# A change to a kernel

A Trainium2 kernel in raw Bass. Each change is traced through the code before it is run; then its result is given, and at the end why.

## The inputs

From the reference program:

~~~python
kernel_name = 'mk_adaln_ffn_d1_seqx_r8_3cc887'
~~~

The reference program's inputs, by name, type and shape:

~~~text
x: float32 [4, 256, 128]
cond_64: float32 [4, 64]
mask_BxS_bf1: bool [4, 256]
L0_cond_g_norm: float32 [128]
L0_cond_Wq: float32 [128, 1024]
L0_cond_Wkv: float32 [128, 128]
L0_cond_q_scale: float32 [64]
L0_cond_k_scale: float32 [64]
L0_cond_null_attn_bias: float32 [16]
L0_cond_w0: float32 [1, 128]
L0_cond_b0: float32 [128]
L0_cond_g0: float32 [128]
L0_cond_w1: float32 [128, 128]
L0_cond_b1: float32 [128]
L0_cond_g1: float32 [128]
L0_cond_w2: float32 [128, 16]
L0_cond_b2: float32 [16]
L0_cond_Wout: float32 [1024, 128]
L0_cond_g_out: float32 [128]
L0_ffn_n1_w: float32 [128]
L0_ffn_n2_w: float32 [128]
L0_ffn_wq: float32 [128, 128]
L0_ffn_wk: float32 [128, 128]
L0_ffn_wv: float32 [128, 128]
L0_ffn_wo: float32 [128, 128]
L0_ffn_qn_w: float32 [8]
L0_ffn_kn_w: float32 [8]
L0_ffn_gate_w: float32 [4, 128]
L0_ffn_e0_up: float32 [256, 128]
L0_ffn_e0_down: float32 [128, 256]
L0_ffn_e1_w1: float32 [256, 128]
L0_ffn_e1_w2: float32 [256, 128]
L0_ffn_e1_down: float32 [128, 256]
L0_ffn_e2_l1: float32 [256, 128]
L0_ffn_e2_l2: float32 [256, 256]
L0_ffn_e2_l3: float32 [256, 256]
L0_ffn_e2_l4: float32 [128, 256]
L0_ffn_e3_down: float32 [128, 128]
L0_ffn_e3_up: float32 [256, 128]
L0_ffn_e3_out: float32 [128, 256]
~~~

## The kernel

This version passes the check below. Parts that the changes do not touch are left out, as marked.

~~~python
from contextlib import ExitStack
import concourse.bass as bass
from concourse import mybir
F32 = mybir.dt.float32
BF16 = mybir.dt.bfloat16
U8 = mybir.dt.uint8
ALU = mybir.AluOpType
ACT = mybir.ActivationFunctionType
AX = mybir.AxisListType
P = 128
B, S, D = 4, 256, 128
T = S // P
H, DH = 16, 64
M = H // 2
HD = D // H
HID = 256
# ... lines 17 to 23 stand in the diff
GT = 3 * P
TW = GT + S
XS = 3 * P
EPS = 1.1920929e-07
FAR = 1e30
ROOM = 60.0
C_GN, C_N1, C_N2, C_QS, C_KS, C_NULL = range(6)
C_ALL = C_NULL + 1
# ... lines 32 to 39 left out
W_QKV = 0
W_O = W_QKV + 3 * D
# ... lines 42 to 51 left out
W_ALL = W_DN + E * 2 * DN
def adaln_ffn(nc, x_d, cols_d, rows_d, small_d, mask_d, wa_d, wb_d, out_d):
    with ExitStack() as ctx:
# ... lines 55 to 63 left out
        cols = sb("cols", [P, C_ALL])
# ... lines 65 to 69 left out
        wb = sb("wb", [P, W_ALL])
        ident = sb("ident", [P, P])
# ... lines 72 to 75 left out
        rms_eps = sb("rms_eps", [P, 4])
# ... lines 77 to 103 left out
        xc = sb("xc", [P, B * T, D])
# ... lines 105 to 108 left out
        keys_space = sb("keys_space", [P, 2 * B * S])
# ... lines 110 to 112 left out
        qt = sb("qt", [P, B, M, S])
# ... lines 114 to 135 left out
        sum_sq = sb("sum_sq", [P, 4])
        ve_rms = sb("ve_rms", [P, 4])
        rs_rms = sb("rs_rms", [P, 4])
        hT2 = sb("hT2", [P, 4 * D])
        s64 = sb("s64", [P, 4, 2 * H])
        v64 = sb("v64", [P, 4, 2 * H])
# ... lines 142 to 149 stand in the diff
        ident_bf = sb("ident_bf", [P, P], BF16)
        later_bf = sb("later_bf", [P, P], BF16)
        gain2 = sb("gain2", [P, HD])
        v2f = sb("v2f", [P, T, H, 32])
        o2s = keys_space[:, B * S:B * S + 1024].rearrange("p (g c) -> p g c", g=2)
        rz2 = sb("rz2", [P, T * 4, 4, 1])
        ao = sb("ao", [P, T, D])
        aoT = sb("aoT", [P, S])
# ... lines 158 to 174 left out
        banks = ps("banks", [P, 4096])
        sc = banks[:, 0:2048]
        oa = banks[:, 2048:3072]
        tm = banks[:, 3072:4096]
# ... lines 179 to 184 stand in the diff
            bias_top table_ready table_stored windows_loaded_0 windows_loaded_1 windows_copied bias_loaded
            x_parts x_stat x_var x_rstd xc_ready xt_done xb_ready kv_proj kv_raw kv_turned kvt_ready ksq_ready kss_raw kss_ready ksr_ready kinv_ready kn_ready
            k_turned kt_ready q_proj qsq_ready qss_raw qss_ready qinv_ready qn_ready q_turned qt_ready
            qk_chunk qk_x exp_done px_exp px_ready mult_done pv_done z_done o_evac
            zmax_done zinv_ready zinv_stored zinv_spread on_ready y_done y_parts y_stat y_var y_rstd y_norm x2_done
            r_stat r_var r_rstd h2_ready h2_turned hT2_ready qkv_done raw_ready sq2_ready s64_ready r64_ready qkn_ready
            v2_done sq_x_ready p3_dve
# ... lines 192 to 194 left out
            gate_exp res_part u_done u_act silu_a h1_ready down_done stored""".split()
# ... lines 196 to 199 left out
            return bass.AP(tensor=src.tensor, offset=src.offset + (2 * g + e) * S, ap=[[0, DH], [32 * S, 4], [1, S]])
        def tiles(a, b):
# ... lines 202 to 210 stand in the diff
            return a.rearrange("p (a c) -> p a c", a=n)
        @block.sync
        def _(sp):
            sp.dma_start(x[:], x_d.rearrange("(n p) d -> p n d", p=P)).then_inc(s["ld_x"], 16)
            sp.dma_start(rows[:], bass.AP(tensor=rows_d.tensor, offset=0, ap=[[0, P], [1, R_ALL]])).then_inc(s["ld_rows"], 16)
            sp.dma_start(cols[:], cols_d).then_inc(s["ld_cols"], 16)
# ... lines 217 to 219 left out
            sp.dma_start(wb[:], wb_d).then_inc(s["ld_wb"], 16)
# ... lines 221 to 245 left out
            with sp.Fori(0, B) as b:
                sp.wait_ge(s["res_part"], T * E * (b + 1))
                sp.dma_start(out_d.rearrange("(b n p) d -> p b n d", p=P, n=T)[:, b], tiles(x, b)).then_inc(s["stored"], 16)
            sp.wait_ge(s["stored"], 16 * B)
        @block.gpsimd
        def _(pool):
# ... lines 252 to 272 left out
            def rstd(var, eps, ve_, out, ready, done, count, base):
                pool.wait_ge(ready, base + 1)
                pool.tensor_tensor(ve_, var, eps[:, 0:var.shape[1]], ALU.add).then_inc(count, 1)
                pool.wait_ge(count, base + 1)
                pool.tensor_tensor(out, ve_, minus_half[:, 0:var.shape[1]], ALU.pow).then_inc(done, 1)
# ... lines 278 to 300 left out
            def normalised(b):
                pool.wait_ge(s["zinv_spread"], 64 * (b + 1))
                pool.wait_ge(s["o_evac"], 2 * (b + 1))
                pool.tensor_tensor(ob[b % 2][:], ob[b % 2][:], spread[:], ALU.mult).then_inc(s["on_ready"], 1)
            def rstd_of_y(b):
                rstd(mv[:, :, 1], ln_eps, ve[:], rs[:], s["y_stat"], s["y_rstd"], s["y_var"], b)
            pool.tensor_copy(ident_bf[:], ident[:])
# ... lines 308 to 337 stand in the diff
                pool.tensor_tensor(quarter(x, h), quarter(x, h), quarter(x2, h), ALU.add).then_inc(s["xs_ready"], 1)
        @block.scalar
        def _(act):
            nc_ = nc.scalar
            def bias_tanh(layer):
                act.wait_ge(s["bias_tanh_in"], layer + 1)
                nc_.activation(ht, hb, ACT.Tanh, scale=0.5).then_inc(s["bias_tanh"], 1)
            def bias_table():
                act.wait_ge(s["bias_top"], 1)
                nc_.activation(table[:, P - 1:P - 1 + S], mb[0:H, S:2 * S], ACT.Exp, bias=top[:, 3:4])
                nc_.activation(null_row, zeros[0:H, :], ACT.Exp, bias=top[:, 0:1]).then_inc(s["table_ready"], 1)
            def keys_values_raw(b):
                act.wait_ge(s["kv_proj"], b + 1)
                nc_.copy(kvs[:, b, 0:P - 1], zb[:, 0:P - 1])
                nc_.copy(kvs[:, b, P:KEYS], zb[:, P:KEYS]).then_inc(s["kv_raw"], 1)
            def keys_values_tokens(b):
                act.wait_ge(s["kv_turned"], b + 1)
                nc_.copy(kvt[:, b].rearrange("p t c -> p (t c)"), zb[:, 0:XS]).then_inc(s["kvt_ready"], 1)
            def key_norms():
                act.wait_ge(s["kvt_ready"], B)
                nc_.activation(ksq, kvt[:].rearrange("p b t c -> p (b t) c")[:, :, 0:DH], ACT.Square).then_inc(s["ksq_ready"], 1)
            def key_roots():
                nc_.preload_act_table(ACT.Sqrt)
                act.wait_ge(s["kss_ready"], 1)
                nc_.activation(ksr[:], kss[:], ACT.Sqrt).then_inc(s["ksr_ready"], 1)
            def keys_out(b):
                act.wait_ge(s["k_turned"], b + 1)
                at = 512 * (b % 2)
# ... lines 366 to 370 left out
            def query_squares(t):
# ... lines 372 to 374 left out
                nc_.activation(qsq[t % 2], slot(t).rearrange("p (h d) -> p h d", h=H), ACT.Square).then_inc(s["qsq_ready"], 1)
            def queries_out(t):
                act.wait_ge(s["q_turned"], t + 1)
                b, i = divmod(t, T)
                nc_.copy(qt[:, b, :, P * i:P * (i + 1)], halves(tm, M)).then_inc(s["qt_ready"], 1)
# ... lines 380 to 412 left out
                keys_out(b)
            queries_out(6)
# ... lines 415 to 431 stand in the diff
                if b:
                    act.wait_ge(s["z_done"], 2 * b - 1 + c // 3)
                k = c % 3 // 2
                nc_.activation(pb[c], sc[:, 1024 * (c % 2):1024 * (c % 2 + 1)], ACT.Exp,
                               bias=key_shift[:, b, k:k + 1]).then_inc(s["exp_done"], 1)
            def extra_weights(b):
# ... lines 438 to 440 left out
                nc_.activation(px[0:2], mb[0:2, 0:32].rearrange("p (e m q) -> p e m q", e=2, m=M), ACT.Exp,
                               bias=key_shift[0:2, b, 2:3]).then_inc(s["px_exp"], 1)
            def evacuate(b, g):
# ... lines 444 to 446 left out
                nc_.copy(ob[b % 2][:, 4 * g:4 * g + 4], halves(oa, 4)).then_inc(s["o_evac"], 1)
# ... lines 448 to 450 left out
            for b in range(B):
                weights(b, 2)
                weights(b, 3)
# ... lines 454 to 469 stand in the diff
                act.wait_ge(s["pv2_done"], 2 * b + g + 1)
                act.wait_ge(s["o2_turned"], b)
                nc_.copy(o2s[:, g], oa[:, 512 * g:512 * (g + 1)]).then_inc(s["o2_evac"], 1)
# ... lines 473 to 503 stand in the diff
                nc_.activation(out, src if width < 512 else halves(src, 2), func, scale=scale).then_inc(s["u_act"], 1)
# ... lines 505 to 519 left out
            nc_.activation(ga[2][:], lg[:], ACT.Exp).then_inc(s["gate_exp"], 1)
# ... lines 521 to 525 left out
        def _(dve):
# ... lines 527 to 541 left out
            def bias_norm(layer, gain):
# ... lines 543 to 546 left out
                v.tensor_tensor(hb, hb, row(gain)[:, None, :].to_broadcast([P, T, D]), ALU.mult).then_inc(s["bias_tanh_in"], 1)
            def bias_silu(layer):
                dve.wait_ge(s["bias_tanh"], layer + 1)
                v.scalar_tensor_tensor(hb, ht, 1.0, hb, ALU.add, ALU.mult).then_inc(s["bias_turn_in"], 1)
            def bias_transposed(layer):
                dve.wait_ge(s["bias_turned"], layer + 1)
                v.tensor_scalar(hT[:], mb[:, 0:S], 0.5, None, ALU.mult).then_inc(s["bias_hT"], 1)
            def transposed(h):
# ... lines 555 to 561 left out
                v.tensor_scalar(xb[:, T * h:T * (h + 1)], src, gain, None, ALU.mult).then_inc(s["xb_ready"], 1)
            def key_sums():
                dve.wait_ge(s["ksq_ready"], 1)
                part = kss[:].rearrange("p b t -> p (b t)")
                v.tensor_reduce(part[:, :, None], ksq, AX.X, ALU.add).then_inc(s["kss_raw"], 1)
                dve.wait_ge(s["kss_raw"], 1)
                v.tensor_scalar(part, part, 1e-24, None, ALU.max).then_inc(s["kss_ready"], 1)
            def keys_scaled():
                dve.wait_ge(s["ksr_ready"], 1)
                v.reciprocal(kin[:], ksr[:]).then_inc(s["kinv_ready"], 1)
                dve.wait_ge(s["kinv_ready"], 1)
                n = 3 * B
                v.tensor_tensor(kn, kvt[:].rearrange("p b t c -> p (b t) c")[:, :, None, 0:DH].to_broadcast([P, n, 2, DH]),
                                kin[:].rearrange("p b t -> p (b t)")[:, :, None, None].to_broadcast([P, n, 2, DH]), ALU.mult).then_inc(s["kn_ready"], 1)
            def query_sums(t):
                dve.wait_ge(s["qsq_ready"], t + 1)
                v.tensor_reduce(qss[:, t, :, None], qsq[t % 2], AX.X, ALU.add).then_inc(s["qss_raw"], 1)
# ... lines 579 to 617 left out
            def shifts():
# ... lines 619 to 630 left out
                v.tensor_scalar(key_shift[:], key_shift[:], shift1[:, 3:4], None, ALU.add).then_inc(s["shifts"], 1)
# ... lines 632 to 672 left out
            def square_sums(first, n, stat):
                part = x2[:, first:first + n]
                v.tensor_tensor(sq_x[:, 0:n], part, part, ALU.mult).then_inc(s["sq_x_ready"], 1)
                n_sq[0] += 1
                dve.wait_ge(s["sq_x_ready"], n_sq[0])
                v.tensor_reduce(sum_sq[:, 0:n, None], sq_x[:, 0:n], AX.X, ALU.add).then_inc(stat, 1)
            def over_rms(first, n, ready):
# ... lines 680 to 711 stand in the diff
                g, k = divmod(c, 3)
                dve.wait_ge(s["exp_done"], 6 * b + c + 1)
                if k < 2:
                    p, w = pb[c].rearrange("p (e m i) -> p e m i", e=2, m=2), eb0[:, :, 4 * g + 2 * k:4 * g + 2 * k + 2]
                else:
                    p, w = pb[c].rearrange("p (e m i) -> p e m i", e=2, m=4), eb1[:, :, 4 * g:4 * g + 4]
                v.tensor_tensor(p, p, w, ALU.mult).then_inc(s["mult_done"], 1)
            def weigh_extra(b):
                dve.wait_ge(s["px_exp"], b + 1)
                v.tensor_tensor(px[0:2], px[0:2], ebx[:], ALU.mult).then_inc(s["px_ready"], 1)
            def inverse_sums(b):
                dve.wait_ge(s["z_done"], 2 * b + 2)
                v.tensor_scalar(zmx[:], zb[:, 0:S], 1e-37, None, ALU.max).then_inc(s["zmax_done"], 1)
                dve.wait_ge(s["zmax_done"], b + 1)
                if b:
                    dve.wait_ge(s["zinv_stored"], 16 * b)
                v.reciprocal(zin[:], zmx[:]).then_inc(s["zinv_ready"], 1)
            def stats_y(b):
                dve.wait_ge(s["y_done"], b + 1)
                for t in range(T):
                    last = v.bn_stats(st[:, t], mb[:, S + D * t:S + D * (t + 1)])
                last.then_inc(s["y_parts"], 1)
                dve.wait_ge(s["consts"], 1)
                dve.wait_ge(s["y_parts"], b + 1)
                for t in range(T):
                    last = v.bn_aggr(mv[:, t], st[:, t])
                last.then_inc(s["y_stat"], 1)
            def scaled_y(b):
                dve.wait_ge(s["y_rstd"], b + 1)
                for t in range(T):
                    last = v.tensor_scalar(yn[:, t], mb[:, S + D * t:S + D * (t + 1)], mv[:, t, 0:1], rs[:, t:t + 1], ALU.subtract, ALU.mult)
                last.then_inc(s["y_norm"], 1)
                dve.wait_ge(s["y_norm"], b + 1)
                v.tensor_tensor(tiles(x2, b), yn[:], row(R_GO)[:, None, :].to_broadcast([P, T, D]), ALU.mult).then_inc(s["x2_done"], 1)
            def norm_y(b):
# ... lines 747 to 753 stand in the diff
                    ins.then_inc(s["part_done"], 1)
# ... lines 755 to 758 left out
                def times(a, n):
                    return a[:, :, None, :].to_broadcast([P, T * H, n, HD])
# ... lines 761 to 774 left out
                part(v.tensor_tensor(pq[:, :, 4], rest[:, 1], pq[:, :, 3], ALU.subtract))
# ... lines 776 to 811 stand in the diff
                for e in range(2):
                    r = slice(DH * e, DH * (e + 1))
                    last = v.tensor_copy(kT2[r, e, 4 * g:4 * g + 4], halves(turned_bf[r, 1024:2048], 4))
                last.then_inc(s["operands2_ready"], 1)
            def weighted_outputs(b):
                dve.wait_ge(s["o2_turned"], b + 1)
                view = tm.rearrange("p (n r k) -> p n r k", n=2 * 4, r=4)
                v.reciprocal(rz2[:], view[:, :, :, HD:HD + 1]).then_inc(s["p4_dve"], 1)
                dve.wait_ge(s["p4_dve"], b + 2)
                v.tensor_tensor(ao[:].rearrange("p t (g r d) -> p (t g) r d", g=4, r=4), view[:, :, :, 0:HD],
                                rz2[:].to_broadcast([P, 2 * 4, 4, HD]), ALU.mult).then_inc(s["ao_ready"], 1)
            def add_attention(b):
# ... lines 824 to 857 stand in the diff
                dve.wait_ge(s["f_rstd"], h + 1)
                over_rms(4 * h, 4, s["f_ready"])
                dve.wait_ge(s["f_turned"], h + 1)
                v.tensor_scalar(xfT[:, 2 * h:2 * h + 2], halves(turned, 2), cols[:, C_N2:C_N2 + 1], D ** 0.5, ALU.mult, ALU.mult).then_inc(s["xfT_ready"], 1)
                dve.wait_ge(s["gate_done"], h + 1)
                v.tensor_copy(quarter(lg, h), halves(logits, 4)).then_inc(s["lg_ready"], 1)
            def silu_expert(b):
                dve.wait_ge(s["u_act"], 7 * b + 5)
                v.scalar_tensor_tensor(si1, th1, 1.0, halves(sc[:, 0:512], 2), ALU.add, ALU.mult).then_inc(s["silu_a"], 1)
# ... lines 867 to 869 left out
                v.tensor_tensor(h1, si1, halves(sc[:, 512:1024], 2), ALU.mult).then_inc(s["h1_ready"], 1)
# ... lines 871 to 923 left out
        def _(pe):
            mm, turn = nc.tensor.matmul, nc.tensor.transpose
# ... lines 926 to 930 left out
            def keys_values(b):
# ... lines 932 to 934 left out
                mm(zb[:, 0:KEYS], wa[:, A_KV:A_KV + 2 * DH], xk[:, b], start=True, stop=True).then_inc(s["kv_proj"], 1)
# ... lines 936 to 1007 left out
            def scores(b, c):
                g, k = divmod(c, 3)
                if 6 * b + c < 2:
                    pe.wait_ge(s["qn_ready"], 2 * B - 1 + c)
                else:
                    pe.wait_ge(s["exp_done"], 6 * b + c - 1)
                for e in range(2):
                    r = slice(DH * e, DH * (e + 1))
                    if k < 2:
                        m0 = 4 * g + 2 * k
                        lhs, rhs = kT[r, b, 0:P], qt[r, b, m0:m0 + 2]
                    else:
                        lhs, rhs = kT[r, b, P:2 * P], qt[r, b, 4 * g:4 * g + 4, P:S]
                    out = sc[:, 1024 * (c % 2) + 512 * e:1024 * (c % 2) + 512 * (e + 1)]
                    last = mm(out.rearrange("p (m i) -> p m i", m=rhs.shape[1]), lhs, rhs, start=True, stop=True)
                last.then_inc(s["qk_chunk"], 1)
            def extra_scores(b):
                if b > 2:
                    pe.wait_ge(s["y_norm"], b - 2)
                elif b == 0:
                    pe.wait_ge(s["qt_ready"], 2 * B)
                for e in range(2):
                    last = mm(mb[0:2, 16 * e:16 * (e + 1)].rearrange("p (m q) -> p m q", q=2), kx[:, b, e],
                              qt[:, b, :, P - 1:S:P], start=True, stop=True)
                last.then_inc(s["qk_x"], 1)
            def values(b, g):
# ... lines 1034 to 1053 left out
            def sums(b, g):
                if g == 0 and b:
                    pe.wait_ge(s["zmax_done"], b)
# ... lines 1057 to 1072 left out
            def out_product(b):
                pe.wait_ge(s["on_ready"], b + 1)
                for t in range(T):
                    for m in range(M):
                        last = mm(mb[:, S + D * t:S + D * (t + 1)], ob[b % 2][:, m, P * t:P * (t + 1)],
# ... lines 1078 to 1097 stand in the diff
            scores(0, 0)
# ... lines 1099 to 1134 stand in the diff
                        for t in range(T):
# ... lines 1136 to 1154 stand in the diff
                for i in range(n):
                    m, e = divmod(8 * g + (4 * k if k < 2 else 0) + i, 2)
# ... lines 1157 to 1160 left out
                    mm(sc[:, at + wide * i:at + wide * (i + 1)], lhs, rhs, start=(i % (n // 2) == 0), stop=False, skip_group_check=True)
                for j in range(2):
                    bank = halves(sc[:, at + 512 * j:at + 512 * (j + 1)], n // 2)
                    last = mm(bank[:, :, 0:P], ident_bf[:], later_bf[:, None, :].to_broadcast([P, n // 2, P]), start=False, stop=True,
                              skip_group_check=True)
                last.then_inc(s["qk2_chunk"], 1)
            def values2(b, g):
# ... lines 1168 to 1174 stand in the diff
                        for r in range(4):
                            out = oa[32 * r:32 * (r + 1), 512 * g + S * k:512 * g + S * (k + 1)]
                            if part == 0:
                                rhs = pb[3 * g + k][:, S * r:S * (r + 1)]
                            else:
                                out, rhs = out[:, P:S], pb[3 * g + 2][:, P * (4 * k + r):P * (4 * k + r + 1)]
                            last = mm(out, v2f[:, part, 8 * g + 4 * k + r], rhs, start=(k == 0 and part == 0), stop=(part == 1),
# ... lines 1182 to 1190 stand in the diff
                        last = turn(tm[:, 512 * t + P * k:512 * t + P * (k + 1)], o2s[:, k // 2, S * (k % 2) + P * t:S * (k % 2) + P * (t + 1)], ident[:])
                last.then_inc(s["o2_turned"], 1)
            def turn_back(b):
                pe.wait_ge(s["ao_ready"], b + 1)
                for t in range(T):
                    last = turn(tm[:, P * t:P * (t + 1)], ao[:, t], ident[:])
                last.then_inc(s["ao_turned"], 1)
            def out_product2(b):
                pe.wait_ge(s["aoT_ready"], b + 1)
# ... lines 1200 to 1247 stand in the diff
                    last = turn(turned[:, D * t:D * (t + 1)], xc[:, 4 * h + t], ident[:])
                last.then_inc(s["f_turned"], 1)
                pe.wait_ge(s["xfT_ready"], h + 1)
                for t in range(4):
                    last = mm(logits[:, E * t:E * (t + 1)], xfT[:, 2 * h + t // 2, P * (t % 2):P * (t % 2 + 1)], wb[:, W_G:W_G + E],
# ... lines 1253 to 1291 left out
            pe.wait_ge(s["exp2_done"], 6 * B)
# ... lines 1293 to 1301 left out
            pe.wait_ge(s["x3_done"], B)
# ... lines 1303 to 1307 left out
def kernel(**a):
# ... lines 1309 to 1317 left out
    cols = np.stack([c["g_norm"], f["n1_w"], f["n2_w"], np.tile(c["q_scale"], 2), np.tile(c["k_scale"], 2),
# ... lines 1319 to 1323 left out
    wb = np.concatenate([f["wq"].T, f["wk"].T, f["wv"].T, f["wo"][OFF:].T, f["gate_w"].T, f["e0_up"].T, f["e1_w1"].T,
# ... lines 1325 to 1342 left out
~~~

## The check

Each version is built for the chip and then run in the instruction-level simulator with its race detector on. The run must end, and the outputs must be finite and agree with the reference within bounds. A version can fail by a data race, a semaphore race, a deadlock, NaN or inf, wrong values, a read of memory that it has not written, or a refusal by the build. The simulator fills memory that was never written with NaN and refuses most reads of bytes that still belong to an earlier tile. The race detector takes semaphore waits and drains, with what follows from them, as order. Queue order serves between TensorE's matmuls and transposes, except in the row-tile case below; on another engine it does not order a compute instruction's write after an earlier compute instruction's read, whatever the distance. It also counts as data races, when nothing orders them, two engines on one PSUM bank and 32-partition quadrant, reads included; two matmuls from different row tiles of one tiling mode into one bank and quadrant; and two Pool instructions in which different Q7 cores both read or both write the same 16 partitions, the cores being counted from each operand's start partition. A wait on an engine's compute instruction covers its earlier compute instructions. Most reads of SBUF or PSUM bytes last written under another tensor's name are refused, padding included.

## Change 1, to the kernel above

~~~diff
--- before.py
+++ after.py
@@ -17,7 +17,7 @@
 E = 4
 SLOT = (0, 1, 0, 0, 1, 0)
 PART_STEPS = 8
-GROUPS = ((0, 2 * T, 0), (2 * T, T, 3072), (3 * T, T, 3072))
+PROJECTED_AT = (0, 0, 3072, 1024)
 OFF = 32
 DN = D - OFF
 KEYS = S + 1
@@ -142,8 +142,8 @@
         r64 = sb("r64", [P, 4, 2 * H])
         i64 = sb("i64", [P, 4, 2 * H])
         qk_raw = sb("qk_raw", [P, 4, 2 * D])
-        sq2 = keys_space[:, 0:4 * 2 * D].rearrange("p (t c) -> p t c", t=4)
-        qkn = qt[:, 2].rearrange("p m i -> p (m i)").rearrange("p (w t c) -> p w t c", w=2, t=B * T)
+        sq2 = keys_space[:, 0:T * 2 * D].rearrange("p (t c) -> p t c", t=T)
+        qkn = keys_space[:, T * 2 * D:2 * T * 2 * D].rearrange("p (w t c) -> p w t c", w=2, t=T)
         parts = sb("parts", [P, 2, T * H, DH // HD, HD], BF16)
         rest = sb("rest", [P, 3, T * H, HD])
         v2 = qt[:, 0].rearrange("p m i -> p (m i)")[:, B * S:2 * B * S].rearrange("p (b t h d) -> p b t h d", b=B, t=T, h=H)
@@ -179,6 +179,7 @@
         turned_bf = banks[:].bitcast(BF16)[:, 2048:4096]
         zb = tm[:, 0:512]
         mb = tm[:, 512:1024]
+        tb = zb[:, S:2 * S]
         names = """ld_x ld_cols ld_rows ld_small ld_mask ld_wa ld_wb
             consts zeroed cleared sums_cleared mask_ready shifts pos_ready
             bias_dve bias_pool bias_var bias_rstd bias_tanh_in bias_tanh bias_turn_in bias_turned bias_hT bias_mm1 bias_mm2
@@ -202,9 +203,8 @@
             return a[:, bass.ds(T * b, T)]
         def quarter(a, h):
             return a[:, 4 * h:4 * (h + 1)]
-        def raw_of(a, i):
-            n = GROUPS[i][1]
-            return a[:, n * (i // 2):n * (i // 2 + 1)]
+        def home(a, i):
+            return a[:, T * (i % 2):T * (i % 2 + 1)]
         def slot(t):
             return banks[:, 1024 * (t % 3):1024 * (t % 3 + 1)]
         def halves(a, n):
@@ -308,30 +308,31 @@
             pool.tensor_copy(later_bf[:], later[:])
             pool.memset(v2f[:], 0.0)
             pool.memset(parts[:], 0.0).then_inc(s["sums_cleared"], 1)
+            def group_rstd(i):
+                rstd(sum_sq[:, 0:T], rms_eps, ve_rms[:, 0:T], rs_rms[:, 0:T], s["r_stat"], s["r_rstd"], s["r_var"], i)
+            def values2_in_place(b):
+                pool.wait_ge(s["v2_done"], b + 1)
+                if b:
+                    pool.wait_ge(s["pv2_done"], 2 * b)
+                pool.tensor_copy(v2f[:, :, :, 0:HD], v2[:, b]).then_inc(s["v2f_ready"], 1)
             normalised(0)
             rstd_of_y(0)
+            group_rstd(0)
+            pool.wait_ge(s["qk_chunk"], 12)
+            pool.memset(qt[:, 1], 0.0).then_inc(s["operands_zeroed"], 1)
             normalised(1)
             rstd_of_y(1)
-            def group_rstd(i):
-                n = GROUPS[i][1]
-                rstd(sum_sq[:, 0:n], rms_eps, ve_rms[:, 0:n], rs_rms[:, 0:n], s["r_stat"], s["r_rstd"], s["r_var"], i)
-            def values2_in_place(b):
-                pool.wait_ge(s["pv2_done"], 2 * b)
-                pool.tensor_copy(v2f[:, :, :, 0:HD], v2[:, b]).then_inc(s["v2f_ready"], 1)
-            group_rstd(0)
-            pool.wait_ge(s["qk_chunk"], 6 * (B - 1))
-            pool.memset(qt[:, 1], 0.0).then_inc(s["operands_zeroed"], 1)
-            normalised(B - 2)
-            normalised(B - 1)
-            pool.wait_ge(s["v2_done"], 1)
+            group_rstd(1)
+            normalised(2)
             values2_in_place(0)
-            rstd_of_y(B - 2)
-            group_rstd(1)
-            rstd_of_y(B - 1)
+            rstd_of_y(2)
             group_rstd(2)
-            pool.wait_ge(s["v2_done"], 3)
-            with pool.Fori(1, B) as b:
-                values2_in_place(b)
+            normalised(3)
+            values2_in_place(1)
+            rstd_of_y(3)
+            group_rstd(3)
+            values2_in_place(2)
+            values2_in_place(3)
             for h in range(2):
                 rstd(sum_sq[:], rms_eps, ve_rms[:], rs_rms[:], s["f_stat"], s["f_rstd"], s["f_var"], h)
                 pool.wait_ge(s["x3_done"], 2 * (h + 1))
@@ -415,17 +416,21 @@
             queries_out(7)
             act.wait_ge(s["shifts"], 1)
             def group_read(i):
-                first, n, at = GROUPS[i]
+                at = PROJECTED_AT[i]
                 act.wait_ge(s["qkv_done"], i + 1)
-                group = halves(banks[:, at:at + 512 * n], n)
-                nc_.copy(raw_of(qk_raw, i), group[:, :, 0:2 * D]).then_inc(s["raw_ready"], 1)
-                nc_.copy(v2[:, first // T:(first + n) // T].rearrange("p b t h d -> p (b t) (h d)"), group[:, :, 2 * D:3 * D]).then_inc(s["v2_done"], 1)
+                group = halves(banks[:, at:at + 512 * T], T)
+                if i > 1:
+                    act.wait_ge(s["qkn_ready"], i - 1)
+                nc_.copy(home(qk_raw, i), group[:, :, 0:2 * D]).then_inc(s["raw_ready"], 1)
+                nc_.copy(v2[:, i].rearrange("p t h d -> p t (h d)"), group[:, :, 2 * D:3 * D]).then_inc(s["v2_done"], 1)
                 act.wait_ge(s["raw_ready"], i + 1)
-                nc_.activation(raw_of(sq2, i), raw_of(qk_raw, i), ACT.Square).then_inc(s["sq2_ready"], 1)
+                if i:
+                    act.wait_ge(s["s64_ready"], i)
+                nc_.activation(sq2, home(qk_raw, i), ACT.Square).then_inc(s["sq2_ready"], 1)
             def group_roots(i):
-                n = GROUPS[i][1]
+                nc_.preload_act_table(ACT.Sqrt)
                 act.wait_ge(s["s64_ready"], i + 1)
-                nc_.activation(r64[:, 0:n], v64[:, 0:n], ACT.Sqrt).then_inc(s["r64_ready"], 1)
+                nc_.activation(home(r64, i), home(v64, i), ACT.Sqrt).then_inc(s["r64_ready"], 1)
                 nc_.preload_act_table(ACT.Exp)
             def weights(b, c):
                 act.wait_ge(s["qk_chunk"], 6 * b + c + 1)
@@ -454,16 +459,17 @@
                 weights(b, 4)
                 evacuate(b, 0)
                 weights(b, 5)
+                if b > 1:
+                    group_read(b - 2)
+                    group_roots(b - 2)
                 evacuate(b, 1)
                 if b < B - 1:
                     weights(b + 1, 0)
                     weights(b + 1, 1)
                     extra_weights(b + 1)
-            group_read(0)
-            group_roots(0)
             def chunk2(b, c):
                 act.wait_ge(s["qk2_chunk"], 6 * b + c + 1)
-                if not (isinstance(b, int) and b == 0):
+                if b:
                     act.wait_ge(s["pv2_done"], 2 * b - 1 + c // 3)
                 nc_.activation(pb[c], sc[:, 1024 * SLOT[c]:1024 * (SLOT[c] + 1)], ACT.Exp, bias=shift2[:, 3:4]).then_inc(s["exp2_done"], 1)
             def evacuate2(b, g):
@@ -473,31 +479,27 @@
             def turned(b):
                 act.wait_ge(s["ao_turned"], b + 1)
                 nc_.copy(aoT[:], tm[:, 0:S]).then_inc(s["aoT_ready"], 1)
-            def second_group(b, group=None):
+            for c in range(5):
+                chunk2(0, c)
+            evacuate2(0, 0)
+            chunk2(0, 5)
+            group_read(2)
+            evacuate2(0, 1)
+            group_roots(2)
+            for b in range(1, B):
+                chunk2(b, 0)
+                if b == 2:
+                    group_read(3)
+                chunk2(b, 1)
+                if b == 2:
+                    group_roots(3)
+                chunk2(b, 2)
                 chunk2(b, 3)
+                evacuate2(b, 0)
+                turned(b - 1)
                 chunk2(b, 4)
-                evacuate2(b, 0)
                 chunk2(b, 5)
-                if group:
-                    group_read(group)
                 evacuate2(b, 1)
-                if group:
-                    group_roots(group)
-            for c in range(3):
-                chunk2(0, c)
-            second_group(0, 1)
-            group_read(2)
-            chunk2(1, 0)
-            chunk2(1, 1)
-            group_roots(2)
-            chunk2(1, 2)
-            turned(0)
-            second_group(1)
-            with act.Fori(2, B) as b:
-                for c in range(3):
-                    chunk2(b, c)
-                turned(b - 1)
-                second_group(b)
             def unit(b, n, out, func=ACT.Gelu, scale=1.0, width=512):
                 act.wait_ge(s["u_done"], 8 * b + n + 1)
                 src = sc[:, 512 * (n % 4):512 * (n % 4) + width]
@@ -680,32 +682,27 @@
                 v.tensor_tensor(xc[:, first:first + n], x2[:, first:first + n], rs_rms[:, 0:n, None].to_broadcast([P, n, D]),
                                 ALU.mult).then_inc(ready, 1)
             def group_sums(i):
-                first, n, _ = GROUPS[i]
-                dve.wait_ge(s["x2_done"], (first + n) // T)
-                square_sums(first, n, s["r_stat"])
+                dve.wait_ge(s["x2_done"], i + 1)
+                square_sums(T * i, T, s["r_stat"])
             def group_scaled(i):
-                first, n, _ = GROUPS[i]
                 dve.wait_ge(s["r_rstd"], i + 1)
-                over_rms(first, n, s["h2_ready"])
+                over_rms(T * i, T, s["h2_ready"])
             def group_gain(i):
-                n = GROUPS[i][1]
                 dve.wait_ge(s["h2_turned"], i + 1)
-                v.tensor_scalar(hT2[:, 0:D * n], (zb if i else mb)[:, 0:D * n], cols[:, C_N1:C_N1 + 1], D ** 0.5, ALU.mult, ALU.mult).then_inc(s["hT2_ready"], 1)
+                v.tensor_scalar(hT2[:, S * (i % 2):S * (i % 2 + 1)], tb, cols[:, C_N1:C_N1 + 1], D ** 0.5, ALU.mult, ALU.mult).then_inc(s["hT2_ready"], 1)
             def group_head_sums(i):
-                n = GROUPS[i][1]
                 dve.wait_ge(s["sq2_ready"], i + 1)
-                v.tensor_reduce(s64[:, 0:n], raw_of(sq2, i).rearrange("p t (h d) -> p t h d", d=HD), AX.X, ALU.add).then_inc(s["p3_dve"], 1)
+                v.tensor_reduce(home(s64, i), sq2.rearrange("p t (h d) -> p t h d", d=HD), AX.X, ALU.add).then_inc(s["p3_dve"], 1)
                 dve.wait_ge(s["p3_dve"], 2 * i + 1)
-                v.tensor_scalar(v64[:, 0:n], s64[:, 0:n], 1.0 / HD, EPS, ALU.mult, ALU.add).then_inc(s["s64_ready"], 1)
+                v.tensor_scalar(home(v64, i), home(s64, i), 1.0 / HD, EPS, ALU.mult, ALU.add).then_inc(s["s64_ready"], 1)
             def group_normalised(i):
-                first, n, _ = GROUPS[i]
                 dve.wait_ge(s["r64_ready"], i + 1)
-                v.reciprocal(i64[:, 0:n], r64[:, 0:n]).then_inc(s["p3_dve"], 1)
+                v.reciprocal(home(i64, i), home(r64, i)).then_inc(s["p3_dve"], 1)
                 dve.wait_ge(s["p3_dve"], 2 * i + 2)
                 for w in range(2):
-                    last = v.tensor_tensor(qkn[:, w, first:first + n].rearrange("p t (h d) -> p t h d", d=HD),
-                                           raw_of(qk_raw, i)[:, :, D * w:D * (w + 1)].rearrange("p t (h d) -> p t h d", d=HD),
-                                           i64[:, 0:n, H * w:H * (w + 1), None].to_broadcast([P, n, H, HD]), ALU.mult)
+                    last = v.tensor_tensor(qkn[:, w].rearrange("p t (h d) -> p t h d", d=HD),
+                                           home(qk_raw, i)[:, :, D * w:D * (w + 1)].rearrange("p t (h d) -> p t h d", d=HD),
+                                           home(i64, i)[:, :, H * w:H * (w + 1), None].to_broadcast([P, T, H, HD]), ALU.mult)
                 last.then_inc(s["qkn_ready"], 1)
                 dve.wait_ge(s["qkn_ready"], i + 1)
             def weigh(b, c):
@@ -747,7 +744,7 @@
                 stats_y(b)
                 scaled_y(b)
             def split(b):
-                q, k = (tiles(qkn[:, w], b).rearrange("p t (h d) -> p (t h) d", d=HD) for w in range(2))
+                q, k = (qkn[:, w].rearrange("p t (h d) -> p (t h) d", d=HD) for w in range(2))
                 kg, pq, pk = rest[:, 0], parts[:, 0], parts[:, 1]
                 n = [0]
                 def part(ins):
@@ -776,36 +773,6 @@
                 after(k2)
                 v.tensor_tensor(pk[:, :, 0], rest[:, 2], pk[:, :, 1], ALU.subtract).then_inc(s["parts_ready"], 1)
                 assert n[0] == PART_STEPS
-            weigh(0, 0)
-            weigh(0, 1)
-            weigh_extra(0)
-            for b in range(B):
-                last = b == B - 1
-                weigh(b, 2)
-                if b > 1:
-                    stats_y(b - 2)
-                weigh(b, 3)
-                if b > 1:
-                    scaled_y(b - 2)
-                if last:
-                    group_sums(0)
-                weigh(b, 4)
-                if last:
-                    group_scaled(0)
-                weigh(b, 5)
-                if last:
-                    group_gain(0)
-                else:
-                    weigh(b + 1, 0)
-                inverse_sums(b)
-                if not last:
-                    weigh(b + 1, 1)
-                    weigh_extra(b + 1)
-            dve.wait_ge(s["sums_cleared"], 1)
-            v.memset(v2f[:, :, :, HD:HD + 1], 1.0).then_inc(s["p4_dve"], 1)
-            group_head_sums(0)
-            group_normalised(0)
-            split(0)
             def operands_out(b, g):
                 dve.wait_ge(s["parts_turned"], 2 * b + g + 1)
                 v.tensor_copy(qT2[:, 4 * g:4 * g + 4], halves(turned_bf[:, 0:1024], 4))
@@ -824,34 +791,70 @@
                 dve.wait_ge(s["wo_done"], b + 1)
                 v.tensor_tensor(tiles(x2, b)[:, :, OFF:D], tiles(x2, b)[:, :, OFF:D],
                                 halves(tm[:, 512:512 + T * DN], T), ALU.add).then_inc(s["x3_done"], 1)
+            weigh(0, 0)
+            weigh(0, 1)
+            weigh_extra(0)
+            for b in range(2):
+                for c in range(2, 6):
+                    weigh(b, c)
+                weigh(b + 1, 0)
+                inverse_sums(b)
+                weigh(b + 1, 1)
+                weigh_extra(b + 1)
+            dve.wait_ge(s["sums_cleared"], 1)
+            v.memset(v2f[:, :, :, HD:HD + 1], 1.0).then_inc(s["p4_dve"], 1)
+            def weigh_with_group(b, i):
+                stats_y(i)
+                weigh(b, 2)
+                scaled_y(i)
+                group_sums(i)
+                weigh(b, 3)
+                group_scaled(i)
+                weigh(b, 4)
+                group_gain(i)
+                weigh(b, 5)
+            weigh_with_group(2, 0)
+            group_head_sums(0)
+            group_normalised(0)
+            split(0)
+            weigh(3, 0)
+            inverse_sums(2)
+            weigh(3, 1)
+            weigh_extra(3)
+            weigh_with_group(3, 1)
             dve.wait_ge(s["operands_zeroed"], 1)
             operands_out(0, 0)
+            group_head_sums(1)
+            group_normalised(1)
             operands_out(0, 1)
+            inverse_sums(3)
             split(1)
-            norm_y(B - 2)
-            group_sums(1)
+            norm_y(2)
+            group_sums(2)
             operands_out(1, 0)
-            group_scaled(1)
-            norm_y(B - 1)
-            group_gain(1)
-            group_sums(2)
+            group_scaled(2)
+            group_gain(2)
             operands_out(1, 1)
-            group_scaled(2)
-            group_head_sums(1)
-            group_gain(2)
-            group_normalised(1)
-            split(2)
             group_head_sums(2)
             group_normalised(2)
-            for b in range(1, B - 1):
-                weighted_outputs(b - 1)
-                operands_out(b + 1, 0)
-                add_attention(b - 1)
-                operands_out(b + 1, 1)
-                if b + 2 < B:
-                    split(b + 2)
-            weighted_outputs(B - 2)
-            add_attention(B - 2)
+            split(2)
+            weighted_outputs(0)
+            norm_y(3)
+            group_sums(3)
+            operands_out(2, 0)
+            group_scaled(3)
+            add_attention(0)
+            operands_out(2, 1)
+            group_gain(3)
+            weighted_outputs(1)
+            group_head_sums(3)
+            group_normalised(3)
+            split(3)
+            add_attention(1)
+            operands_out(3, 0)
+            operands_out(3, 1)
+            weighted_outputs(2)
+            add_attention(2)
             def gate_inputs(h, turned, logits):
                 dve.wait_ge(s["x3_done"], 2 * h + 2)
                 square_sums(4 * h, 4, s["f_stat"])
@@ -1078,20 +1081,16 @@
                                   wa[:, A_O + D * m:A_O + D * (m + 1)], start=(m == 0), stop=(m == M - 1))
                 last.then_inc(s["y_done"], 1)
             def turn2(i):
-                first, n, _ = GROUPS[i]
                 pe.wait_ge(s["h2_ready"], i + 1)
-                if i:
-                    pe.wait_ge(s["v2_done"], i)
-                for t in range(n):
-                    last = turn((zb if i else mb)[:, D * t:D * (t + 1)], xc[:, first + t], ident[:])
+                for t in range(T):
+                    last = turn(tb[:, D * t:D * (t + 1)], xc[:, T * i + t], ident[:])
                 last.then_inc(s["h2_turned"], 1)
             def project2(i):
-                _, n, at = GROUPS[i]
-                if i:
-                    pe.wait_ge(s["y_norm"], B)
+                at = PROJECTED_AT[i]
                 pe.wait_ge(s["hT2_ready"], i + 1)
-                for t in range(n):
-                    last = mm(banks[:, at + 512 * t:at + 512 * t + 3 * D], hT2[:, P * t:P * (t + 1)], wb[:, W_QKV:W_QKV + 3 * D], start=True, stop=True)
+                for t in range(T):
+                    last = mm(banks[:, at + 512 * t:at + 512 * t + 3 * D], hT2[:, S * (i % 2) + P * t:S * (i % 2) + P * (t + 1)],
+                              wb[:, W_QKV:W_QKV + 3 * D], start=True, stop=True)
                 last.then_inc(s["qkv_done"], 1)
             pe.wait_ge(s["qt_ready"], T)
             pe.wait_ge(s["kt_ready"], B)
@@ -1099,36 +1098,8 @@
             turn_queries(7)
             scores(0, 1)
             extra_scores(0)
-            for b in range(B):
-                last = b == B - 1
-                scores(b, 2)
-                scores(b, 3)
-                scores(b, 4)
-                values(b, 0)
-                scores(b, 5)
-                sums(b, 0)
-                values(b, 1)
-                if not last:
-                    scores(b + 1, 0)
-                    scores(b + 1, 1)
-                    extra_scores(b + 1)
-                else:
-                    turn2(0)
-                sums(b, 1)
-                if last:
-                    pe.wait_ge(s["ld_wb"], 16)
-                    pe.wait_ge(s["exp_done"], 6 * B)
-                    project2(0)
-                    out_product(b - 1)
-                elif b:
-                    pe.wait_ge(s["px_exp"], b + 2)
-                    out_product(b - 1)
             def turn_parts(b, g):
                 pe.wait_ge(s["parts_ready"], b + 1)
-                if not (isinstance(b, int) and b == 0):
-                    pe.wait_ge(s["exp2_done"], 6 * b - 4 + 3 * g)
-                elif g:
-                    pe.wait_ge(s["operands2_ready"], 1)
                 for w in range(2):
                     by_token = parts[:, w].rearrange("p (t h) s d -> p t (h s d)", t=T)
                     for m in range(4):
@@ -1136,19 +1107,8 @@
                             at = 1024 * w + S * m + P * t
                             last = turn(turned_bf[:, at:at + P], by_token[:, t, P * (4 * g + m):P * (4 * g + m + 1)], ident_bf[:])
                 last.then_inc(s["parts_turned"], 1)
-            def scores2(b, c, following=True):
+            def scores2(b, c):
                 g, k = divmod(c, 3)
-                start = isinstance(b, int) and b == 0
-                if c == 0:
-                    pe.wait_ge(s["operands2_ready"], 2 * b + 1)
-                    if not start:
-                        pe.wait_ge(s["exp2_done"], 6 * b)
-                elif c == 1:
-                    pe.wait_ge(s["operands2_ready"], 2 * b + 2)
-                elif c == 4 and following:
-                    pe.wait_ge(s["operands2_ready"], 2 * b + 3)
-                else:
-                    pe.wait_ge(s["exp2_done"], 6 * b + {2: 1, 3: 3, 4: 2, 5: 4}[c])
                 at = 1024 * SLOT[c]
                 n = 4 if k < 2 else 8
                 wide = 1024 // n
@@ -1168,7 +1128,7 @@
                 pe.wait_ge(s["exp2_done"], 6 * b + 3 * g + 3)
                 pe.wait_ge(s["v2f_ready"], b + 1)
                 pe.wait_ge(s["p4_dve"], 1)
-                if not (isinstance(b, int) and b == 0):
+                if b:
                     pe.wait_ge(s["o2_evac"], 2 * b - 1 + g)
                 for k in range(2):
                     for part in range(2):
@@ -1182,9 +1142,8 @@
                                       skip_group_check=True)
                 last.then_inc(s["pv2_done"], 1)
             def turn_outputs(b):
-                pe.wait_ge(s["v2_done"], 3)
                 pe.wait_ge(s["o2_evac"], 2 * (b + 1))
-                if not (isinstance(b, int) and b == 0):
+                if b:
                     pe.wait_ge(s["x3_done"], b)
                 for t in range(T):
                     for k in range(4):
@@ -1200,48 +1159,137 @@
                 for t in range(T):
                     last = mm(tm[:, 512 + DN * t:512 + DN * (t + 1)], aoT[:, P * t:P * (t + 1)], wb[:, W_O:W_O + DN], start=True, stop=True)
                 last.then_inc(s["wo_done"], 1)
-            def last_out_product():
-                pe.wait_ge(s["y_norm"], B - 1)
-                out_product(B - 1)
-            def attend2(b, following):
-                scores2(b, 0)
-                scores2(b, 1)
-                turn_outputs(b - 1)
-                scores2(b, 2)
-                if following:
-                    turn_parts(b + 1, 0)
-                turn_back(b - 1)
-                scores2(b, 3)
-                values2(b, 0)
-                scores2(b, 4, following)
-                out_product2(b - 1)
-                scores2(b, 5)
-                if following:
-                    turn_parts(b + 1, 1)
-                values2(b, 1)
-            def first_attend2():
-                scores2(0, 0)
-                scores2(0, 1)
-                scores2(0, 2)
-                turn_parts(1, 0)
-                scores2(0, 3)
-                values2(0, 0)
-                last_out_product()
-                scores2(0, 4)
-                turn2(1)
-                scores2(0, 5)
-                turn_parts(1, 1)
-                project2(1)
-                values2(0, 1)
-                turn2(2)
-                project2(2)
+            def attend_with_group(b, i):
+                scores(b, 2)
+                scores(b, 3)
+                scores(b, 4)
+                values(b, 0)
+                scores(b, 5)
+                turn2(i)
+                sums(b, 0)
+                pe.wait_ge(s["ld_wb"], 16)
+                pe.wait_ge(s["exp_done"], 6 * b + 5)
+                project2(i)
+            for b in range(2):
+                for c in range(2, 5):
+                    scores(b, c)
+                values(b, 0)
+                scores(b, 5)
+                sums(b, 0)
+                values(b, 1)
+                scores(b + 1, 0)
+                scores(b + 1, 1)
+                extra_scores(b + 1)
+                sums(b, 1)
+                if b:
+                    pe.wait_ge(s["px_exp"], b + 2)
+                    out_product(b - 1)
+            attend_with_group(2, 0)
+            values(2, 1)
             pe.wait_ge(s["v2_done"], 1)
+            scores(3, 0)
+            scores(3, 1)
+            extra_scores(3)
+            sums(2, 1)
+            pe.wait_ge(s["px_exp"], 4)
+            out_product(1)
+            attend_with_group(3, 1)
+            pe.wait_ge(s["exp_done"], 6 * B)
             turn_parts(0, 0)
+            values(3, 1)
+            pe.wait_ge(s["operands2_ready"], 1)
             turn_parts(0, 1)
-            first_attend2()
-            with pe.Fori(1, B - 1) as b:
-                attend2(b, True)
-            attend2(B - 1, False)
+            sums(3, 1)
+            pe.wait_ge(s["v2_done"], 2)
+            scores2(0, 0)
+            pe.wait_ge(s["operands2_ready"], 2)
+            scores2(0, 1)
+            pe.wait_ge(s["exp2_done"], 1)
+            scores2(0, 2)
+            pe.wait_ge(s["y_norm"], 2)
+            out_product(2)
+            pe.wait_ge(s["exp2_done"], 2)
+            turn_parts(1, 0)
+            pe.wait_ge(s["exp2_done"], 3)
+            scores2(0, 3)
+            values2(0, 0)
+            pe.wait_ge(s["operands2_ready"], 3)
+            scores2(0, 4)
+            turn2(2)
+            pe.wait_ge(s["exp2_done"], 4)
+            scores2(0, 5)
+            pe.wait_ge(s["exp2_done"], 5)
+            turn_parts(1, 1)
+            pe.wait_ge(s["zmax_done"], B)
+            pe.wait_ge(s["y_norm"], 3)
+            project2(2)
+            values2(0, 1)
+            pe.wait_ge(s["exp2_done"], 6)
+            scores2(1, 0)
+            pe.wait_ge(s["operands2_ready"], 4)
+            scores2(1, 1)
+            pe.wait_ge(s["v2_done"], 3)
+            turn_outputs(0)
+            pe.wait_ge(s["exp2_done"], 7)
+            scores2(1, 2)
+            pe.wait_ge(s["exp2_done"], 9)
+            scores2(1, 3)
+            pe.wait_ge(s["ao_ready"], 1)
+            out_product(3)
+            values2(1, 0)
+            pe.wait_ge(s["exp2_done"], 8)
+            turn_parts(2, 0)
+            turn_back(0)
+            pe.wait_ge(s["operands2_ready"], 5)
+            scores2(1, 4)
+            out_product2(0)
+            pe.wait_ge(s["exp2_done"], 10)
+            scores2(1, 5)
+            pe.wait_ge(s["exp2_done"], 11)
+            turn_parts(2, 1)
+            values2(1, 1)
+            pe.wait_ge(s["exp2_done"], 12)
+            scores2(2, 0)
+            turn2(3)
+            pe.wait_ge(s["operands2_ready"], 6)
+            project2(3)
+            pe.wait_ge(s["y_norm"], 4)
+            turn_outputs(1)
+            pe.wait_ge(s["v2_done"], 4)
+            scores2(2, 1)
+            pe.wait_ge(s["exp2_done"], 13)
+            scores2(2, 2)
+            pe.wait_ge(s["exp2_done"], 15)
+            scores2(2, 3)
+            values2(2, 0)
+            turn_back(1)
+            pe.wait_ge(s["exp2_done"], 14)
+            scores2(2, 4)
+            out_product2(1)
+            pe.wait_ge(s["exp2_done"], 16)
+            scores2(2, 5)
+            pe.wait_ge(s["exp2_done"], 17)
+            turn_parts(3, 0)
+            values2(2, 1)
+            pe.wait_ge(s["operands2_ready"], 7)
+            pe.wait_ge(s["exp2_done"], 18)
+            scores2(3, 0)
+            turn_parts(3, 1)
+            turn_outputs(2)
+            pe.wait_ge(s["operands2_ready"], 8)
+            scores2(3, 1)
+            pe.wait_ge(s["exp2_done"], 19)
+            scores2(3, 2)
+            pe.wait_ge(s["exp2_done"], 21)
+            scores2(3, 3)
+            values2(3, 0)
+            turn_back(2)
+            pe.wait_ge(s["exp2_done"], 20)
+            scores2(3, 4)
+            out_product2(2)
+            pe.wait_ge(s["exp2_done"], 22)
+            scores2(3, 5)
+            values2(3, 1)
             def gate(h, turned, logits):
                 pe.wait_ge(s["f_ready"], h + 1)
                 for t in range(4):
~~~

### Trace

1. The hunks in order.
   - GROUPS becomes PROJECTED_AT (0, 0, 3072, 1024), so there are four groups of one batch each.
   - sq2 is now keys_space columns 0:512 and qkn is 512:1024 (it was in qt[:, 2]).
   - tb = zb[:, 256:512] is new.
   - home() picks a half of the T-pair buffers by i % 2.
   - Pool: group_rstd, the memset of qt[:, 1] and values2_in_place are rescheduled, with the memset at qk_chunk 12.
   - Scalar: group_read and group_roots move into batches 2 and 3, and the second phase is unrolled.
   - Vector: weigh_with_group interleaves stats_y, group_sums, group_scaled and group_gain with the chunks. group_gain reads tb.
   - Tensor: turn2 writes tb, project2 loses its y_norm wait, attend_with_group is new, and the second attention is unrolled with hand-written waits.

2. Bank arithmetic. banks is 4096 fp32 columns, 512 to a bank. sc is banks 0-3, oa 4-5, and tm 6-7. zb is tm 0:512, which is bank 6; mb is bank 7. tb is zb 256:512, the upper half of bank 6. project2(0) and project2(1) write banks 0-1, project2(2) banks 6-7, project2(3) banks 2-3.

3. Memset of qt[:, 1]. `pool.wait_ge(s["qk_chunk"], 12)` counts the twelve chunks of batches 0 and 1. extra_scores(1) also reads qt[:, 1], and it is issued after scores(1, 1), before scores(1, 5). A wait on the later instruction covers it. This closes.

4. First-phase progress, as a deadlock test.
   - weigh_with_group(2, 0) begins with stats_y(0), which needs y_done 1; out_product(0) runs in the tensor loop at b=1.
   - scaled_y(0) raises x2_done to 1, and group_sums(0) raises r_stat. On Pool, group_rstd(0) precedes the qk_chunk 12 wait, so r_rstd reaches 1.
   - group_scaled(0) raises h2_ready. turn2(0) follows scores(2, 5), which needs exp_done 16, chunk (2, 3), and no later Vector work.
   - project2(0) needs exp_done 17, chunk (2, 4). Scalar reaches that before group_read(0).
   - group_roots(0) needs s64_ready 1 from group_head_sums(0), after weigh(2, 5); weights(2, 5) precedes it on Scalar.
   - weigh(3, 0) needs weights(3, 0), after evacuate(2, 1). inverse_sums(2) needs z_done 6 from sums(2, 1), which follows scores(3, 1) at exp_done 18.
   
   No cycle shows in these printed lines.

5. project2(0) against the sc users. It overwrites columns within 0:1024, banks 0-1. The last even chunk of batch 2 is (2, 4), whose Exp read is covered by `pe.wait_ge(s["exp_done"], 6 * b + 5)`, value 17. Chunk (2, 5) lies in banks 2-3. scores(3, 0) reuses banks 0-1 only after `pe.wait_ge(s["v2_done"], 1)`, and v2_done follows the raw copy on Scalar, a wait covering earlier instructions. This place closes.

6. The single sq2 buffer. group_read(i) waits s64_ready i before Square, and the reduction reading sq2 precedes that increment. qkn(i) is rewritten after split(i - 1) on Vector; split's own waits are partly left out. Whether columns 0:1024 of keys_space still hold live keys while batch 3 is scored depends on left-out lines, so nothing is concluded.

7. tb and its bank. Who else uses bank 6 between turn2 and group_gain? In attend_with_group(2, 0) the tensor order is:
   `scores(b, 5)`, `turn2(i)`, `sums(b, 0)`, then the ld_wb and exp_done waits, then `project2(i)`.
   turn2(0) writes zb 256:512 and raises h2_turned to 1. Vector then runs `dve.wait_ge(s["h2_turned"], i + 1)` and reads all 128 partitions of tb in the tensor_scalar of group_gain. sums(2, 0) is next on the tensor queue. The result of sums is what inverse_sums reads, `zb[:, 0:S]` after z_done 2b+2, so sums writes bank 6, columns 0:256.

8. Does something hold sums(2, 0) until group_gain(0) has read? The hT2_ready wait stands in project2, after sums. The visible wait in sums is zmax_done b, here 2, raised by inverse_sums(1), before weigh_with_group(2, 0). Lines 1057-1072 are left out. The data sums(2, 0) needs are group-0 weights, chunks 0 to 2, and mult_done for these is at most 15, reached at weigh(2, 2). The Scalar wait `z_done >= 2b-1+c//3` before reusing pb[c] agrees that z_done 2b+1 frees chunks 0 to 2. group_gain(0) comes after weigh(2, 4), count 17. So a natural wait in sums does not reach it.

9. Could order run the other way, sums complete before the read? group_gain waits only h2_turned 1, raised by the last transpose, before sums. The Vector instructions before it, weigh(2, 3) and weigh(2, 4), wait on exp_done. group_scaled waits r_rstd. None waits on z_done 5. So neither side waits for the other on the printed lines.

10. Does the column split help? The Trainium skill's PSUM page states that a TensorE write and a VectorE access to one bank and 32-partition quadrant at once collide, even on disjoint columns. tb is read in every quadrant, so any rows sums writes overlap. The old code turned group 0 into mb, bank 7, while sums(3, 1) wrote zb, bank 6, and turned the later groups into zb after the sums were over. Sharing the bank across a following sums is new. The same occurs for i = 1 in attend_with_group(3, 1).

11. Second-phase places, briefly.
    - turn2(2) uses tb after sums(3, 1). project2(2) on banks 6-7 waits zmax_done 4, y_norm 3 and hT2_ready 3, so inverse_sums(3) and tb are finished.
    - turn_outputs(0) on banks 6-7 waits v2_done 3, which closes against group_read(2).
    - out_product(3) writes mb after ao_ready 1, so weighted_outputs(0) has read tm.
    - turn2(3) writes bank 6 after values2(1, 1). Scalar's aoT copy of bank 6 precedes aoT_ready, which out_product2(0) waited on.
    - project2(3) writes banks 2-3. SLOT gives chunks 1 and 4 to that half, and chunk (1, 4) is index 10, released by exp2_done 11, waited earlier. scores2(2, 1) waits v2_done 4.
    
    These close.

12. Forecast. The unordered pair is the group_gain(0) read of bank 6 against the sums(2, 0) writes to bank 6, and it is met in the first attention, before the second phase. A left-out wait in sums could still close it, but its data needs do not call for one. The keys_space reuse is a weaker, unseen concern that would also tend to appear as a race. A PSUM bank conflict is the expected failure.

Verdict before the run: it fails with a data race (chance of passing: 27 in 100).

### Result

The version failed with a data race.

~~~text
PsumBankConflict: PSUM bank conflict (core 0): DVE READ(banks) and the earlier PE WRITE(banks) both use PSUM bank 6, partitions 0-31, and nothing orders them: the earlier instruction is PE instruction #348 and engine DVE is only synchronized with PE instructions through #339.
Prior Instruction I-1811 :  PE Matmult out=[dt.float32@banks_set+3199:[[4096, 32], [128, 2]]] in=[dt.float32@px_set:[[32, 128], [1, 2]], dt.float32@sum_rows_set:[[128, 128], [1, 32]]] start_tensor_calc=False stop_tensor_calc=False tile_size=(128, 32) tile_position=(0, 0) 
Current Instruction I-906 : DVE TensorScalarPtr wait:S[h2_turned]>=1 out=[dt.float32@hT2_set:[[512, 128], [1, 256]]] in=[dt.float32@banks_set+3328:[[4096, 128], [1, 256]], dt.float32@cols_set+1:[[6, 128], [1, 1]], 11.313708498984761] op0=AluOpType.mult reverse0=False op1=AluOpType.mult reverse1=False apply_transpose=False is_tensor_scalar_addr=False is_scalar_tensor_tensor=False is_tensor_tensor_scan=False negate_second_output=False  update:S[hT2_ready]++1
~~~

## Trying a fix

Steps 7 to 9 found it: DVE I-906 is `group_gain(0)` reading tb at `banks_set+3328`; PE I-1811, #348, belongs to `sums(2, 0)`, past #339. `sums(b, 0)` needs its own `hT2_ready` wait; transposing after it could clear bits that `sums(b, 1)` likely needs.

~~~diff
--- before.py
+++ after.py
@@ -1167,4 +1167,5 @@
                 scores(b, 5)
                 turn2(i)
+                pe.wait_ge(s["hT2_ready"], i + 1)
                 sums(b, 0)
                 pe.wait_ge(s["ld_wb"], 16)
~~~

The new wait puts the bank 6 writes of `sums(2, 0)` and `sums(3, 0)` after the Vector reads of tb. Those reads need chunk 4 of the same batch, whose scores precede `turn2` and whose Exp waits on earlier sums, so no cycle appears. Later uses of tb already wait in `project2` before bank 6 is rewritten. The remaining risk is a hidden fault, chiefly in the left-out layout of `keys_space` or in the unrolled second attention. Chance of passing: 75 in 100.

The patched version passed the check.

The run bears out that holding `sums(b, 0)` for `hT2_ready` orders the pair; the patched version was not run on a chip. This cures the fault and gives up the overlap of those sums with `weigh(b, 4)` and `group_gain(i)`, which follow `group_scaled(i)` on Vector. For `i = 1` the wait follows from the same order, without a message of its own. Moving `sums(b, 0)` after `project2(i)` is another place, not run here. The body of `sums` is left out; that I-1811 belongs to `sums(2, 0)` follows from the order, since only that call stands between `turn2(0)` and the `hT2_ready` wait in `project2(0)` that would order a bank 6 write after the read.

## Why change 1 failed

The deciding rule, one PSUM bank and 32-partition quadrant for two engines, comes from the check and the Trainium skill's PSUM page. Before the change, group 0 was turned into bank 7, and the later groups into bank 6 only after the last sums.

A chip would be harmed if the accesses overlapped: that page measures errors and mostly wrong reads for TensorE writes against VectorE reads, disjoint columns included.

The trace in hindsight. The forecast was right. Steps 7, 9 and 10 decided it and hold, together with the conclusion of step 8. Step 8's list of the data that `sums(2, 0)` needs leaves out `px`, which I-1811 reads; `weigh_extra(2)` makes it before `weigh_with_group(2, 0)`, so the conclusion stands. Step 8 rested on left-out lines of `sums`, reasoning that "a natural wait in sums does not reach it"; the message confirms that nothing there orders the pair. Step 7 inferred the sums' target from `inverse_sums`; the printed addresses, columns 127 and 255 of bank 6, agree. Step 6's open doubt about `keys_space` is settled for this check, because the patched version keeps both `sq2` and `qkn` there and passes.

To carry over. When two engines access one PSUM bank and 32-partition quadrant, reads included, check that a wait orders one access after the other, in either direction; disjoint columns give no protection.
